# Contraction-split dense projections, GpSimd share of the first step's low parts, and a reordered routing tail

A Trainium2 kernel in raw Bass, reviewed for correctness before it was run.

## The reference

~~~python
import numpy as np
import jax
import jax.numpy as jnp
def _softmax(x, axis=-1):
    return jax.nn.softmax(x, axis=axis)
def _gelu(x):
    return jax.nn.gelu(x, approximate=True)
def _silu(x):
    return jax.nn.silu(x)
def _sigmoid(x):
    return jax.nn.sigmoid(x)
def _layernorm(x, axis=-1, eps=1e-05):
    m = jnp.mean(x, axis=axis, keepdims=True)
    v = jnp.var(x, axis=axis, keepdims=True)
    return (x - m) / jnp.sqrt(v + eps)
def _scatter_add(tgt, idx, src, axis=0):
    return tgt.at[idx].add(src)
def _segment_sum(src, seg, n):
    return jax.ops.segment_sum(src, seg, n)
kernel_name = 'mk_gps_d1_gnn_r16_05cc9f'
def setup_inputs(seed: int=0):
    np.random.seed(seed)
    _w = jnp.asarray
    def _rec_inputs():
        import jax
        import jax.numpy as jnp
        _gk = jax.random.key(seed)
        x = -6.415e-05 + 1 * jax.random.normal(jax.random.fold_in(_gk, 1), (625, 1024), jnp.float32)
        _s = jax.random.randint(jax.random.fold_in(_gk, 2), (10000,), 0, 625, jnp.int32)
        _d = jax.random.randint(jax.random.fold_in(_gk, 3), (10000,), 0, 625, jnp.int32)
        _loop = jnp.arange(625, dtype=jnp.int32)
        src = jnp.concatenate([_s, _d, _loop])
        dst = jnp.concatenate([_d, _s, _loop])
        _o = jnp.argsort(dst, stable=True)
        src = src[_o]
        dst = dst[_o]
        return (x, src, dst)
    x, src, dst = _rec_inputs()
    def _L0_gnn_setup():
        import jax, jax.numpy as jnp
        import numpy as np
        NEG_SLOPE = 0.1
        EPS = 1e-05
        key = jax.random.key(seed)
        k1, k2, k3, k4, k5 = jax.random.split(key, 5)
        N, E, DIN, DOUT = (625, 10000, 1024, 1024)
        x = jax.random.normal(k1, (N, DIN), dtype=jnp.float32)
        W = jax.random.normal(k2, (DIN, DOUT), dtype=jnp.float32) * 0.02
        a = jax.random.normal(k3, (1, 2 * DOUT), dtype=jnp.float32) * 0.02
        src = jax.random.randint(k4, (E,), 0, N, dtype=jnp.int64)
        dst = jax.random.randint(k5, (E,), 0, N, dtype=jnp.int64)
        return {'x': x, 'W': W, 'a': a, 'src': src, 'dst': dst}
    _L0_gnn_all = _L0_gnn_setup()
    _L0_gnn_in = {k: v for k, v in _L0_gnn_all.items() if k in ('W', 'a')}
    del _L0_gnn_all
    def _L0_mix_setup():
        import jax, jax.numpy as jnp
        import numpy as np
        B, N, D, H = (4, 256, 1024, 16)
        HD = D // H
        def _kernel(x):
            return jax.nn.elu(x) + 1.0
        key = jax.random.key(seed)
        k1, k2, k3, k4 = jax.random.split(key, 4)
        x = jax.random.normal(k1, (B, N, D), dtype=jnp.float32)
        w_qkv = jax.random.normal(k2, (3 * D, D), dtype=jnp.float32) * (1.0 / np.sqrt(D))
        w_out = jax.random.normal(k3, (D, D), dtype=jnp.float32) * (1.0 / np.sqrt(D))
        b_out = jax.random.normal(k4, (D,), dtype=jnp.float32) * 0.01
        return {'x': x, 'w_qkv': w_qkv, 'w_out': w_out, 'b_out': b_out}
    _L0_mix_all = _L0_mix_setup()
    _L0_mix_in = {k: v for k, v in _L0_mix_all.items() if k in ('w_qkv', 'w_out', 'b_out')}
    del _L0_mix_all
    def _L0_ffn_setup():
        import jax, jax.numpy as jnp
        import numpy as np
        B, S, H = (4, 128, 1024)
        E, K = (8, 2)
        I_R, I_S = (4 * H, 8 * H)
        CAP_FACTOR = 1.25
        SCALE = 1.0
        key = jax.random.key(seed)
        ks = jax.random.split(key, 9)
        std = 0.02
        return {'x': jax.random.normal(ks[0], (B, S, H), jnp.float32), 'router_w': std * jax.random.normal(ks[1], (E, H), jnp.float32), 'rg': std * jax.random.normal(ks[2], (E, H, I_R), jnp.float32), 'ru': std * jax.random.normal(ks[3], (E, H, I_R), jnp.float32), 'rd': std * jax.random.normal(ks[4], (E, I_R, H), jnp.float32), 'sg': std * jax.random.normal(ks[5], (H, I_S), jnp.float32), 'su': std * jax.random.normal(ks[6], (H, I_S), jnp.float32), 'sd': std * jax.random.normal(ks[7], (I_S, H), jnp.float32)}
    _L0_ffn_all = _L0_ffn_setup()
    _L0_ffn_in = {k: v for k, v in _L0_ffn_all.items() if k in ('router_w', 'rg', 'ru', 'rd', 'sg', 'su', 'sd')}
    del _L0_ffn_all
    return {'x': x, 'src': src, 'dst': dst, 'L0_gnn_W': _L0_gnn_in['W'], 'L0_gnn_a': _L0_gnn_in['a'], 'L0_mix_w_qkv': _L0_mix_in['w_qkv'], 'L0_mix_w_out': _L0_mix_in['w_out'], 'L0_mix_b_out': _L0_mix_in['b_out'], 'L0_ffn_router_w': _L0_ffn_in['router_w'], 'L0_ffn_rg': _L0_ffn_in['rg'], 'L0_ffn_ru': _L0_ffn_in['ru'], 'L0_ffn_rd': _L0_ffn_in['rd'], 'L0_ffn_sg': _L0_ffn_in['sg'], 'L0_ffn_su': _L0_ffn_in['su'], 'L0_ffn_sd': _L0_ffn_in['sd']}
def reference(x, src, dst, L0_gnn_W, L0_gnn_a, L0_mix_w_qkv, L0_mix_w_out, L0_mix_b_out, L0_ffn_router_w, L0_ffn_rg, L0_ffn_ru, L0_ffn_rd, L0_ffn_sg, L0_ffn_su, L0_ffn_sd):
    import jax
    import jax.numpy as jnp
    def _L0_gnn_ref(x, W, a, src, dst):
        import jax, jax.numpy as jnp
        import numpy as np
        NEG_SLOPE = 0.1
        EPS = 1e-05
        N = x.shape[0]
        d = W.shape[1]
        h = x @ W
        a_l, a_r = (a[0, :d], a[0, d:])
        al = h @ a_l
        ar = h @ a_r
        e = jnp.exp(-jax.nn.leaky_relu(al[src] + ar[dst], negative_slope=NEG_SLOPE))
        rowsum = jax.ops.segment_sum(e, src, num_segments=N)
        h_prime = jax.ops.segment_sum(e[:, None] * h[dst], src, num_segments=N)
        h_prime = h_prime / (rowsum[:, None] + EPS)
        return jax.nn.elu(h_prime)
    def _L0_mix_ref(x, w_qkv, w_out, b_out):
        import jax, jax.numpy as jnp
        import numpy as np
        B, N, D, H = (4, 256, 1024, 16)
        HD = D // H
        def _kernel(x):
            return jax.nn.elu(x) + 1.0
        b, n, d = x.shape
        qkv = x @ w_qkv.T
        qkv = qkv.reshape(b, n, 3, H, HD)
        q, k, v = (qkv[:, :, 0], qkv[:, :, 1], qkv[:, :, 2])
        q = _kernel(q)
        k = _kernel(k)
        kv = jnp.einsum('bnhd,bnhm->bhdm', k, v)
        z = 1.0 / (jnp.einsum('bnhd,bhd->bnh', q, k.sum(axis=1)) + 1e-06)
        out = jnp.einsum('bnhd,bhdm,bnh->bnhm', q, kv, z)
        out = out.reshape(b, n, d)
        return out @ w_out.T + b_out
    def _L0_ffn_ref(x, router_w, rg, ru, rd, sg, su, sd):
        import jax, jax.numpy as jnp
        import numpy as np
        B, S, H = (4, 128, 1024)
        E, K = (8, 2)
        I_R, I_S = (4 * H, 8 * H)
        CAP_FACTOR = 1.25
        SCALE = 1.0
        b, s, h = x.shape
        T = b * s
        capacity = max(int(CAP_FACTOR * T / E), 1)
        xf = x.reshape(T, h)
        eps = jnp.finfo(x.dtype).eps
        xn = xf * jax.lax.rsqrt(jnp.mean(xf * xf, axis=-1, keepdims=True) + eps)
        logits = xn @ router_w.T
        probs = jax.nn.softmax(logits, axis=-1)
        topk_p, topk_i = jax.lax.top_k(probs, K)
        rw = topk_p / jnp.sum(topk_p, axis=-1, keepdims=True)
        one_hot = jax.nn.one_hot(topk_i, E, dtype=x.dtype)
        mask = one_hot.sum(1)
        wdense = (one_hot * rw[..., None]).sum(1)
        sel = mask.T.astype(bool)
        order = jnp.argsort(~sel, axis=1, stable=True)
        dispatch = order[:, :capacity]
        count = sel.sum(axis=1)
        valid = (jnp.arange(capacity)[None, :] < count[:, None]).astype(x.dtype)
        xg = xf[dispatch]
        gate = jax.nn.silu(jnp.einsum('ech,ehi->eci', xg, rg))
        up = jnp.einsum('ech,ehi->eci', xg, ru)
        eout = jnp.einsum('eci,eih->ech', gate * up, rd)
        w = jnp.take_along_axis(wdense.T, dispatch, axis=1)
        contrib = eout * (w * valid)[..., None]
        routed = jnp.zeros_like(xf).at[dispatch.reshape(-1)].add(contrib.reshape(-1, h))
        shared = jax.nn.silu(x @ sg) * (x @ su) @ sd
        return shared + SCALE * routed.reshape(b, s, h)
    xn = _layernorm(x, axis=-1)
    x = x + _L0_gnn_ref(xn, L0_gnn_W, L0_gnn_a, src, dst) + _L0_mix_ref(xn[None], L0_mix_w_qkv, L0_mix_w_out, L0_mix_b_out)[0]
    x = x + _L0_ffn_ref(_layernorm(x, axis=-1)[None], L0_ffn_router_w, L0_ffn_rg, L0_ffn_ru, L0_ffn_rd, L0_ffn_sg, L0_ffn_su, L0_ffn_sd)[0]
    return x
_drawn_inputs = setup_inputs
def setup_inputs(seed=0):
    import zlib
    import numpy as np
    out = dict(_drawn_inputs(seed))
    spreads = {}
    factors = {'L0_mix_b_out': 2.704}
    for name, (base, spread) in spreads.items():
        noise = np.random.default_rng([zlib.crc32(name.encode()), seed]).standard_normal(out[name].shape)
        drawn = base * np.exp(spread * noise) if base else spread * noise
        out[name] = jnp.asarray(drawn.astype(out[name].dtype))
    for name, factor in factors.items():
        out[name] = (out[name] * factor).astype(out[name].dtype)
    return out
~~~

## The kernel before

This version passed the check below.

Parts that the change does not touch are left out, as marked.

~~~python
from contextlib import ExitStack
import numpy as np
import concourse.bass as bass
from concourse import mybir
F32 = mybir.dt.float32
F32R = mybir.dt.float32r
BF16 = mybir.dt.bfloat16
F16 = mybir.dt.float16
I32 = mybir.dt.int32
U32 = mybir.dt.uint32
ALU = mybir.AluOpType
ACT = mybir.ActivationFunctionType
AXX = mybir.AxisListType.X
P = 128
N = 625
TP = 125
NT = N // TP
D = 1024
KT = D // P
HALF = 512
E = 8
CAP = int(1.25 * N / E)
GROWS = 112
IR = 4 * D
IS = 8 * D
NE = 20625
U16 = mybir.dt.uint16
EC = NE // P
REST = NE - P * EC
EG = 27
NG = 6
ECP = EG * NG
LOW, HIGH = 16.0, 65536.0
SC = (N + 1) // 2
HW = 314
NP2 = 2 * HW
HALVES = ((0, HW), (HW, HW))
HEADS = 16
HD = 64
PAIRS = HEADS // 2
EPS = 1e-5
RMS_EPS = float(np.finfo(np.float32).eps)
FMAX = float(np.finfo(np.float32).max)
SLOPE = 0.1
Q = 4
RING = 7
UNITS = 33
U = 35
TOGETHER = 2
RAW = 8
BLK = 30
NPROD = 7
STEPS = E * Q
USED0 = RING + 1
ONE = 1
A0, X0, R0 = 0, 2, 6
T_BANK = (A0 + 1, A0)
TB = (5, 6, 7)
TB_Y = (1, 5, 0)
GW = 256
G_K, G_V, G_Q, G_OUT = 4, 8, 12, 16
ACT_CHUNKS = (3, 5, 7, 9, 11, 13, 15, 17, 19, 21, 23, 25)
SLOTS = 7
DVE_ONEHOTS = 2 * EG - len(ACT_CHUNKS)
VW = P + 2
FE_Q = 4 * NT
TRIPLES = ((0, 3), (3, 3), (6, 2))
RANK_BANK, TOK_BANK, LG_BANK = 0, 1, 1
LATE_TOK_BANK = R0
AGG_BANK = (7, 0, 1, 2)
V_BANK = (3, 4, 1, 2, 0)
KV_BANK = (3, 4, 1)
Q_PARTS = ((0, 1), (2,), (3,), ())
Q_BANK = (7, 2, 0, 3, 4, 1)
ATT_BANK = ((4, 1, 7), (2, 0, 3))
F_A11, F_S3, F_S2, F_A12, F_S1, F_A22, F_S4 = range(NPROD)
R_A11, R_A21, R_A22, R_A12 = range(4)
FACTOR_RAW = (R_A11, R_A21, R_A21, R_A12, R_A11, R_A22, R_A12)
SUM_BEFORE = (0, 1, 2, 0, 3, 0, 4)
B11, B21, T1, B22, T2, T3, T4 = range(NPROD)
FACTOR_TOK = (B11, T3, T2, B21, T1, T4, B22)
BLK_HI = (B11, B21, B22, T1, T3, T2, T4)
BLK_LO = (B11, B21, B22, T1, T3, T2, T4)
BANKS = ((X0, X0 + 1, X0 + 2, X0 + 3), (R0, R0 + 1, X0 + 2, X0 + 3))
TO_B, TO_E7, TO_C, TO_D = 1, 2, 3, 4
SPARE = 7
class Order:
    def __init__(self, s, gate, sd, rd, a_bank, seq=tuple(range(NPROD)), banks=BANKS, paired=False):
        self.s, self.gate, self.sd, self.rd = s, gate, sd, rd
        self.a_bank, self.seq, self.banks, self.paired = a_bank, seq, banks, paired
# ... lines 91 to 105 left out
    def block(self, u):
        return u if u <= self.s else u - (NPROD - 4)
    def raw(self, u):
        if self.shared(u):
            i = self.seq[u - self.s]
# ... lines 111 to 114 left out
STEP = Order(s=0, gate=(7, 15), sd=23, rd=25, a_bank=(A0, R0))
FIRST = Order(s=0, sd=7, gate=(9, 17), rd=25, a_bank=(A0, X0), seq=(F_A11, F_A12, F_S3, F_S2, F_S1, F_A22, F_S4),
              banks=((X0, X0 + 1, X0 + 2, X0 + 3), (R0, R0 + 1, X0 + 3, X0 + 2)), paired=True)
LAST = Order(s=24, gate=(0, 8), sd=31, rd=16, a_bank=(A0, X0))
def build(nc, x, src, dst, W, a, w_qkv, w_out, b_out, router_w, rg, ru, rd, sg, su, sd, out):
    ctx = ExitStack()
    sems = {}
    def sem(name):
        if name not in sems:
            sems[name] = ctx.enter_context(nc.semaphore(name))
# ... lines 125 to 184 left out
    C = place("C", [TP, NT, SC, 2], F32)
# ... lines 186 to 229 left out
    KV = place("KV", [P, PAIRS, VW], F32)
# ... lines 231 to 267 left out
    S = [place(f"S{i}", [TP, NT, E // 2, CAP], BF16, at=at) for i, at in enumerate((eout_at, eout_at))]
# ... lines 269 to 285 left out
    PS = [ctx.enter_context(nc.psum_tensor(f"ps{b}", [P, HALF], F32)) for b in range(8)]
    y_rows = nc.dram_tensor("y_rows", [N, D], F32).ap()
    eout_d = nc.dram_tensor("eout_d", [(E + 1) * CAP, D], F32).ap()
# ... lines 289 to 315 left out
    def group_done(engine, g):
        if G_Q <= g < G_OUT:
            engine.wait_ge(sem("q_ps"), 4 * (g - G_Q + 1))
        else:
            engine.wait_ge(sem("proj"), proj_n(g, NT - 1))
    def fill_banks(n):
        return TB if n < 2 * NT else TB[:2]
    def fill_bank(n):
        return turned_y(n - YT0, True) if n >= YT0 else PS[fill_banks(n)[n % len(fill_banks(n))]]
    def tokens_part(hi, lo, n, j):
        t, half = divmod(j, 2)
        s = (slice(None), slice(4 * half, 4 * half + 4), slice(t * TP, (t + 1) * TP))
# ... lines 328 to 334 left out
    YA = [sum(1 if t != 2 or h == 0 else 2 for t in range(NT) for h in range(2)
              if 2 * t + h <= j and not (h == 0 and t > 2)) for j in range(2 * NT)]
    YD = [sum(1 for t in (2, 3, 4) if 2 * t <= j) for j in range(2 * NT)]
    def turned_y(j, whole=False):
        bank = PS[TB_Y[j % 3]]
        return bank if whole else bank[:, 0:4 * TP].rearrange("p (k n) -> p k n", k=4)
    def f32(b):
        return y_in[b][:] if b in y_in else tok_32[b][:]
    def raw_at_(q, b):
        return raw[(q * BLK + b) % RAW]
    def raw_sem(q, b):
        return sem(f"raw_in{(q * BLK + b) % RAW}")
    def raw_full(e, q, b):
        return e * (16 * Q * BLK // RAW) + 16 * ((q * BLK + b) // RAW + 1)
    def weights_part(g, i):
        ks = slice(2 * i, 2 * i + 2)
        return wT_hi[g % 2][:, ks, :], wT_lo[g % 2][:, ks, :], quarter(g)[:, ks, :]
    def quarter(g):
        return wl[g // 2 % 2][:].rearrange("p (k n) -> p k n", k=KT)[:, :, (g % 2) * GW:(g % 2 + 1) * GW]
    block = ctx.enter_context(nc.Block())
    @block.sync
    def _(sp):
        sp.dma_start(src_i[:, 0:EC], src[0:P * EC].rearrange("(p c) -> p c", p=P)).then_inc(sem("src_in"), 16)
        sp.wait_ge(sem("pad_set"), 2)
        sp.dma_start(src_i[0:REST, EC:ECP], src[P * EC:NE].rearrange("(p c) -> p c", p=REST)).then_inc(sem("src_in"), 16)
        sp.wait_ge(sem("src_in"), 32)
        sp.wait_ge(sem("dst_in"), 32)
        for t in range(NT):
            for rows in (slice(0, GROWS), slice(GROWS, TP)):
                sp.dma_start(resid[rows, t, :], x_t[t, rows]).then_inc(sem("x_in"), 16)
        for n, v in enumerate(loads):
# ... lines 366 to 369 left out
        def step(e, q, order=STEP, part=slice(None)):
# ... lines 371 to 377 left out
            for b, v in list(enumerate(blocks))[part]:
                if order is FIRST and b == SPARE:
                    sp.wait_ge(sem("lo_done"), count(e, q, U, U + order.at(F_S2) + 1))
                elif b >= RAW:
                    sp.wait_ge(sem("lo_done"), count(e, q, U, U + order.last_unit[b - RAW] + 1))
                else:
                    sp.wait_ge(sem("lo_done"), count(e, q, U, STEP.last_unit[b - RAW + BLK] + 1))
                sp.dma_start(raw_at_(q, b)[:].rearrange("p (k n) -> p k n", k=v.shape[1]),
                             v).then_inc(raw_sem(q, b), 16)
# ... lines 387 to 400 left out
        SPLIT = (slice(0, GROWS), slice(GROWS, TP))
        for t in range(NT - 1):
            sp.wait_ge(sem("sd_added"), count(E - 1, Q - 1, 2 * NT, 2 * t + 2 + ONE))
            for rows in SPLIT:
                sp.dma_start(out_t[t, rows], resid[rows, t, :]).then_inc(sem("out_stored"), 16)
        for half in range(2):
            c = slice(half * HALF, (half + 1) * HALF)
            sp.wait_ge(sem("sd_added"), count(E - 1, Q - 1, 2 * NT, 2 * (NT - 1) + half + 1 + ONE))
            for rows in SPLIT:
                sp.dma_start(out_t[NT - 1, rows, c], resid[rows, NT - 1, c]).then_inc(sem("out_stored"), 16)
        sp.wait_ge(sem("out_stored"), 2 * 16 * (NT + 1))
    @block.gpsimd
    def _(pool):
        chain = [0]
        def link(ins):
            chain[0] += 1
            ins.then_inc(sem("pool_chain"), 1)
            pool.wait_ge(sem("pool_chain"), chain[0])
        nc.gpsimd.memset(src_i[:, EC:ECP], -2).then_inc(sem("pad_set"), 1)
        nc.gpsimd.memset(dst_i[:, EC:ECP], -2).then_inc(sem("pad_set"), 1)
        nc.gpsimd.iota(iota_h[:], [[1, 640]], base=0, channel_multiplier=0,
                       allow_small_or_imprecise_dtypes=True).then_inc(sem("iota_done"), 1)
        pool.wait_ge(sem("dst_in"), 32)
        pool.dma_start(a_bc[:], a[0, :].partition_broadcast(TP)).then_inc(sem("a_in"), 16)
        pool.dma_start(rw_in[:], router_w).then_inc(sem("rw_in"), 16)
        link(nc.gpsimd.memset(tok_cur[:], 0))
        nc.gpsimd.memset(pos_u[:], 0).then_inc(sem("pos_clear"), 1)
        link(nc.gpsimd.memset(ones[:], 1.0))
        link(nc.gpsimd.affine_select(out=ident[:], in_=ones[:], pattern=[[-1, P]], compare_op=ALU.is_equal,
# ... lines 430 to 441 left out
        link(nc.gpsimd.iota(tok_b[:, :, 1], [[1, NT]], base=0, channel_multiplier=0,
                            allow_small_or_imprecise_dtypes=True))
        nc.gpsimd.memset(rwT[:].bitcast(F32), 0.0).then_inc(sem("const_done"), 1)
        pool.wait_ge(sem("rwT_lo"), 1)
        pool.dma_start(b_bc[:], b_out.partition_broadcast(TP)).then_inc(sem("b_in"), 16)
        pool.wait_ge(sem("b_in"), 16)
        pool.wait_ge(sem("xn_done"), NT)
        for t in range(NT):
            nc.gpsimd.tensor_tensor(resid[:, t, :], resid[:, t, :], b_bc[:], ALU.add).then_inc(sem("biased"), 1)
        pool.wait_ge(sem("agg_ps"), 2 * NT)
        nc.gpsimd.memset(vv[:, :, :, P:VW], 1.0).then_inc(sem("v_ones"), 1)
        pool.wait_ge(sem("tok_done"), 1)
        def gather():
            nc.gpsimd.indirect_dma_start(
                out=xg[:], out_offset=None, in_=y_rows,
                in_offset=bass.IndirectOffsetOnAxis(ap=tok_cur[:, 0:1], axis=0)).then_inc(sem("xg_in"), 16)
        link(nc.gpsimd.tensor_copy(tok_cur[0:CAP, :], tok_u[:, 0:1]))
        gather()
        pool.wait_ge(sem("tok_done"), 3)
        link(nc.gpsimd.memset(eout[:], 0.0))
        pool.sem_inc(sem("eout_clear"), 1)
        def turn_over(e):
            pool.wait_ge(sem("rd_added"), e * (2 * Q) + 2)
            pool.dma_start(eout_d[bass.ds(e * CAP, CAP), :], eout[:]).then_inc(sem("eout_stored"), 16)
            pool.wait_ge(sem("eout_stored"), e * 16 + 16)
            pool.sem_inc(sem("turns"), 1)
            nc.gpsimd.memset(eout[:], 0.0).then_inc(sem("eout_clear"), 1)
        with pool.Fori(0, E - 1) as e:
            turn_over(e)
            pool.wait_ge(sem("t_done"), e * (2 * Q) + 2 * Q)
            pool.sem_inc(sem("turns"), 1)
            nc.gpsimd.tensor_copy(tok_cur[0:CAP, :], tok_u[:, bass.ds(e + 1, 1)]).then_inc(sem("tok_copied"), 1)
            pool.wait_ge(sem("tok_copied"), e + 1)
            pool.sem_inc(sem("turns"), 1)
            gather()
        turn_over(E - 1)
        pool.wait_ge(sem("rd_added"), 2 * Q * E + 2)
        pool.dma_start(eout_d[E * CAP:(E + 1) * CAP, :], eout[:]).then_inc(sem("eout_stored"), 16)
        pool.wait_ge(sem("eout_stored"), 16 * (E + 1))
        for t in range(NT):
            for c in range(2):
                if t >= 2:
                    last = (LAST.s - 2, LAST.s - 1, LAST.s + F_S1, LAST.s + F_A22, LAST.s + F_S4,
                            LAST.s + F_S4)[2 * (t - 2) + c]
                    pool.wait_ge(sem("lo_done"), count(E - 1, Q - 1, U, U + last + 1))
                nc.gpsimd.indirect_dma_start(
                    out=got[c][t][:], out_offset=None, in_=eout_d,
# ... lines 489 to 491 left out
    def _(act):
        def count_group(gr, between):
# ... lines 494 to 507 left out
            for dt in range(NT):
                act.wait_ge(sem("count_done"), gr * NT + dt + 1)
                if dt == 0 and gr >= 2:
                    act.wait_ge(sem("counted"), 2 * (gr - 1))
                nc.scalar.copy(v_int[gr % 2][:, dt, :], PS[dt][0:TP, 0:SC]).then_inc(sem("count_out"), 1)
        def w_hi(g):
            if g % 2 == 0:
                act.wait_ge(sem(f"wl_in{g // 2}"), 16)
            if g == 1:
                act.wait_ge(sem("counted"), 2 * NG)
            if g >= 2:
                act.wait_ge(sem("proj"), proj_n(g - 2, NT - 1))
            nc.scalar.copy(wT_hi[g % 2][:], quarter(g)).then_inc(sem("w_hi"), 1)
        def first_std():
            act.wait_ge(sem("var_done"), 1)
            nc.scalar.activation(rstd[:].unsqueeze(2), mv[:, :, 1:2], ACT.Sqrt).then_inc(sem("std_done"), 1)
        def split_hi(n, part):
            act.wait_ge(sem("turned"), n + 1)
            nc.scalar.copy(part[0], part[2]).then_inc(sem("turned_hi"), 1)
        def w_part(g, i):
            if i == 0:
                act.wait_ge(sem(f"wl_in{g // 2 % 2}"), 16 * (g // 4 + 1))
                group_done(act, g - 2)
            hi, lo, w = weights_part(g, i)
            nc.scalar.copy(hi, w).then_inc(sem("w_hi"), 1)
        def feature_exp(n, parts, cols):
            act.wait_ge(sem("fm_done"), n + 1)
# ... lines 535 to 538 left out
        def factor_hi(e, q, order, i):
# ... lines 540 to 543 left out
            else:
                act.wait_ge(raw_sem(q, r), raw_full(e, q, r))
            act.wait_ge(sem("unit_used"), count(e, q, U, u + 1 - RING + USED0))
            if order is FIRST and i in (F_A22, F_S4):
                act.wait_ge(sem("sums_y"), 4)
                act.wait_ge(sem("block_lo"), 2)
            nc.scalar.copy(c_hi[u % RING][:], raw_at_(q, r)[:]).then_inc(sem("hi_done"), 1)
        act.dma_start(dst_i[:, 0:EC], dst[0:P * EC].rearrange("(p c) -> p c", p=P)).then_inc(sem("dst_in"), 16)
        act.wait_ge(sem("pad_set"), 2)
# ... lines 553 to 561 left out
        act.wait_ge(sem("const_done"), 1)
        nc.scalar.copy(rw_half(0), rw_in[:].rearrange("p (k n) -> p k n", k=KT)).then_inc(sem("rwT_hi"), 1)
        w_hi(1)
        w_hi(2)
        for half in range(2):
            for t in range(NT):
                act.wait_ge(sem("proj"), proj_n(2 * half + 1, t))
                nc.scalar.copy(h[:, t, half * HALF:(half + 1) * HALF], PS[t][0:TP, :]).then_inc(sem("h_out"), 1)
                if half == 1 and t < 4:
                    w_part(G_K, t)
# ... lines 572 to 618 left out
        def copy_y(t):
            for half in range(2):
                act.wait_ge(sem("turned"), YT0 + 2 * t + half + 1)
                ps = turned_y(2 * t + half)
                for late, cols in enumerate(y_columns(t)):
                    if cols and not (half == 0 and late):
                        b = (B11, B21, None, B22)[2 * late + half]
                        nc.scalar.copy(f32(b)[:, :, cols[0]], ps[:, :, cols[1]]).then_inc(sem("y_copied"), 1)
        for t in range(NT):
            act.wait_ge(sem("var_done"), t + 2)
# ... lines 629 to 631 left out
        def block_hi(b):
# ... lines 633 to 637 left out
            else:
                act.wait_ge(sem("sums_y"), {T1: 1, T2: 2, T3: 3, T4: 4}[b])
            nc.scalar.copy(tok_hi[b][:], f32(b)).then_inc(sem("block_hi"), 1)
        def rms_root():
            act.wait_ge(sem("rms_done"), 1)
            nc.scalar.activation(rr["r"][:, 0:NT], rr["ms"][:, 0:NT], ACT.Sqrt).then_inc(sem("rms_sqrt"), 1)
        def logits_out(hf):
            act.wait_ge(sem("lgT_ps"), hf + 1)
            o, w = HALVES[hf]
            nc.scalar.copy(lgT[:, o:o + w], PS[hf][0:2 * E, 0:w]).then_inc(sem("lgT_out"), 1)
        def softmax_exp():
            act.wait_ge(sem("lg_done"), 1)
            nc.scalar.activation(rt["pr"][:], rt["lg"][:], ACT.Exp).then_inc(sem("pr_done"), 1)
        def step(e, q, order=STEP):
            def hi(u):
                if order.shared(u):
                    return factor_hi(e, q, order, order.seq[u - order.s])
                r = order.raw(u)
                act.wait_ge(raw_sem(q, r), raw_full(e, q, r))
                act.wait_ge(sem("unit_used"), count(e, q, U, u + 1 - RING + USED0))
                nc.scalar.copy(c_hi[u % RING][:], raw_at_(q, r)[:]).then_inc(sem("hi_done"), 1 + (U - UNITS) * (u == UNITS - 1))
            def silu_routed(b):
                act.wait_ge(sem("unit_used"), count(e, q, U, order.a_end[b] + USED0))
                act.wait_ge(sem("tlo_done"), count(e, q, 2, ONE))
                nc.scalar.activation(r_h[b][:], PS[order.a_bank[b]][0:CAP, :], ACT.Silu).then_inc(sem("silu_done"), 1)
            def product_done(j, i):
# ... lines 664 to 667 left out
            def seed(j, n):
                a, c, b, d = order.banks[j]
                to = {TO_B: b, TO_C: c, TO_D: d}[n]
                product_done(j, {TO_B: F_A11, TO_C: F_S2, TO_D: F_S1}[n])
                nc.scalar.copy(PS[to][:, 0:HW], PS[a][:, 0:HW]).then_inc(sem("seeded"), 1)
            def keep_e7(j):
                product_done(j, F_S3)
                nc.scalar.copy(s_up[:, j, 0:HW], PS[order.banks[j][3]][:, 0:HW]).then_inc(sem("seeded"), 1)
            def silu_shared(j, hf):
                product_done(j, (F_A12, F_S4)[hf])
                if order is FIRST and j == 0 and hf == 0:
                    act.wait_ge(sem("y_stored"), 2 * 16 * NT)
                nc.scalar.activation(s_gate[:, j, hf * HW:(hf + 1) * HW], PS[order.banks[j][2 + hf]][:, 0:HW],
                                     ACT.Silu).then_inc(sem("silu_done"), 1)
            def shared_seeds(j, *between):
                for f, n in zip((lambda: seed(j, TO_B), lambda: keep_e7(j), lambda: seed(j, TO_C),
                                 lambda: silu_shared(j, 0), lambda: seed(j, TO_D), lambda: silu_shared(j, 1)),
                                between + ((),) * 6):
                    f()
                    for u in n:
                        hi(u)
            def turned_hi(b):
                act.wait_ge(sem("t_done"), count(e, q, 2, b + 1))
                nc.scalar.copy(hT_hi[:, b * 4 * CAP:(b + 1) * 4 * CAP],
                               PS[T_BANK[b]][:, 0:4 * CAP]).then_inc(sem("thi_done"), 1)
            def tokens_hi(half):
                act.wait_ge(sem("xgT_ps"), e * 2 + (half + 1))
                nc.scalar.copy(xgT_hi[:, half * 4 * CAP:(half + 1) * 4 * CAP],
                               PS[A0 + half][:, 0:4 * CAP]).then_inc(sem("xg_hi"), 1)
            if order is LAST:
                for u in range(15):
                    hi(u)
                silu_routed(0)
                for u in range(15, 19):
                    hi(u)
                turned_hi(0)
# ... lines 704 to 790 left out
    def _(dve):
        chain = [0]
        def link(ins):
            chain[0] += 1
            ins.then_inc(sem("dve_chain"), 1)
            dve.wait_ge(sem("dve_chain"), chain[0])
        V = nc.vector
        dve.wait_ge(sem("src_in"), 32)
# ... lines 799 to 809 left out
        def add_digits(gr, part):
            if part == 0:
                dve.wait_ge(sem("count_out"), gr * NT + NT)
            ts = slice(0, 3) if part == 0 else slice(3, NT)
            v = v_int[gr % 2][:].bitcast(U16).rearrange("p t (c two) -> p t c two", two=2)[:, ts]
            if gr == 0:
                V.tensor_copy(C[:, ts], v).then_inc(sem("counted"), 1)
            else:
                dve.wait_ge(sem("counted"), 2 * gr - 1 + part)
                V.tensor_tensor(C[:, ts], C[:, ts], v, ALU.add).then_inc(sem("counted"), 1)
        def w_lo(g):
            dve.wait_ge(sem("w_hi"), g + 1)
            V.tensor_tensor(wT_lo[g % 2][:], quarter(g), wT_hi[g % 2][:].bitcast(F32),
                            ALU.subtract).then_inc(sem("w_lo"), 1)
        def count_group(gr, between):
            for c in range(EG):
                col = gr * EG + c
                slot_free(dve, gr, c)
                V.tensor_scalar(oh_d[slot(gr, c)][:, 0:626], iota_h[:, 0:626], dst_f[:, col:col + 1], None,
                                ALU.is_equal).then_inc(sem("onehot"), 1)
                if c not in ACT_CHUNKS:
                    V.tensor_scalar(oh_s[slot(gr, c)][:, 0:314], iota_h[:, 0:314], src_f[:, col:col + 1],
                                    dig_f[:, col:col + 1], ALU.is_equal, ALU.mult).then_inc(sem("onehot"), 1)
                if c in between:
                    between[c]()
# ... lines 835 to 869 left out
        def first_sums():
            ra, rc, rd_, rb = [raw_at_(0, FIRST.b0 + r)[:] for r in (R_A11, R_A21, R_A22, R_A12)]
            rs = raw_at_(0, SPARE)[:]
            for r in (R_A21, R_A22):
                dve.wait_ge(raw_sem(0, r), raw_full(0, 0, r))
            V.tensor_tensor(rc, ra, rc, ALU.subtract).then_inc(sem("sums"), 1)
            dve.wait_ge(sem("sums"), 1)
            V.tensor_tensor(rs, rd_, rc, ALU.subtract).then_inc(sem("sums"), 1)
            dve.wait_ge(sem("sums"), 2)
            dve.wait_ge(sem("lo_done"), U + 2)
            V.tensor_tensor(ra, rs, ra, ALU.add).then_inc(sem("sums"), 1)
            V.tensor_tensor(rb, rb, rs, ALU.subtract).then_inc(sem("sums"), 1)
        def factor_sum(e, q, order, i):
            b11, b21, b22, b12 = [order.b0 + r for r in (R_A11, R_A21, R_A22, R_A12)]
# ... lines 884 to 1056 left out
        def residual_add(half, t):
            dve.wait_ge(sem("proj"), proj_n(G_OUT + 2 * half + 1, t))
            r = resid[:, t, half * HALF:(half + 1) * HALF]
            V.tensor_tensor(r, PS[t][0:TP, :], r, ALU.add).then_inc(sem("o_out"), 1)
# ... lines 1061 to 1084 left out
        def block_sum(n, to, a, b):
            dve.wait_ge(sem("sums_y"), n - 1)
            V.tensor_tensor(f32(to), f32(a), f32(b), ALU.subtract).then_inc(sem("sums_y"), 1)
        def block_lo(b):
            dve.wait_ge(sem("block_hi"), BLK_HI.index(b) + 1)
            if b not in y_in:
                dve.wait_ge(sem("sums_y"), {B22: 2, T1: 2, T3: 3, T2: 4, T4: 4}[b])
            V.tensor_tensor(tok_lo[b][:], f32(b), tok_hi[b][:].bitcast(F32), ALU.subtract).then_inc(sem("block_lo"), 1)
        def mean_squares():
            link(V.tensor_tensor(rr["ms"][:, 0:NT], rstd[:], rstd[:], ALU.mult))
            link(V.tensor_tensor(rr["ms"][:, 0:NT], rr["ms"][:, 0:NT], mv[:, :, 1], ALU.mult))
            V.tensor_scalar(rr["ms"][:, 0:NT], rr["ms"][:, 0:NT], RMS_EPS, None, ALU.add).then_inc(sem("rms_done"), 1)
        for t in (2, 3, 4):
            dve.wait_ge(sem("turned"), YT0 + 2 * t + 1)
            if t == 2:
                V.memset(f32(B22)[:, :, N - HW:HW], 0.0).then_inc(sem("pad"), 1)
            dve.wait_ge(sem("y_copied"), YA[4])
            cols, part = y_columns(t)[1]
            V.tensor_tensor(f32(T1)[:, :, cols], turned_y(2 * t)[:, :, part], f32(B11)[:, :, cols],
                            ALU.subtract).then_inc(sem("T1_part"), 1)
            if t == 2:
                mean_squares()
            if t == 3:
                block_lo(B11)
        V.tensor_scalar(f32(T1)[:, :, N - HW:HW], f32(B11)[:, :, N - HW:HW], -1.0, None,
# ... lines 1110 to 1115 left out
        T = rt
# ... lines 1117 to 1119 left out
        def choose():
# ... lines 1121 to 1127 left out
            link(V.tensor_reduce(rr["mx"][:, 0:NT], T["lg"][:], AXX, ALU.max))
            V.tensor_tensor(T["lg"][:], T["lg"][:], wide(rr["mx"]), ALU.subtract).then_inc(sem("lg_done"), 1)
        def choose_two():
            dve.wait_ge(sem("pr_done"), 1)
# ... lines 1132 to 1166 left out
        def slot_tokens(part, es):
# ... lines 1168 to 1172 left out
            V.tensor_copy(tok_u[:, es], slot_tok[:, es]).then_inc(sem("tok_done"), 1)
        def kept():
            dve.wait_ge(sem("S_done"), 2)
            dve.wait_ge(sem("pos_clear"), 1)
            link(V.tensor_scalar(T["keep"][:], T["rank"][:], float(CAP), None, ALU.is_lt))
            link(V.tensor_scalar(T["slot"][:], T["rank"][:], float(CAP - 1), None, ALU.min))
            link(V.tensor_tensor(T["slot"][:], T["slot"][:], iotaslot[:].unsqueeze(1).to_broadcast(bc), ALU.add))
        def choice_row(choice):
            for c, (oh, kv_, ps_) in ((choice, (("oh1", "k1", "p1"), ("oh2", "k2", "p2"))[choice]),):
                link(V.tensor_tensor(T["t1"][:], T[oh][:], T["keep"][:], ALU.mult))
                link(V.tensor_reduce(rr[kv_][:, 0:NT], T["t1"][:], AXX, ALU.add))
                link(V.tensor_tensor(T["t2"][:], T[oh][:], T["slot"][:], ALU.mult))
                link(V.tensor_reduce(rr[ps_][:, 0:NT], T["t2"][:], AXX, ALU.add))
                link(V.tensor_copy(pos_u[0:TP, c, 0:NT], rr[ps_][:, 0:NT]))
                link(V.tensor_tensor(rr[kv_][:, 0:NT], rr[kv_][:, 0:NT], rr["den"][:, 0:NT], ALU.mult))
                link(V.tensor_tensor(wts[:, c, 0:NT], rr[kv_][:, 0:NT], T["v8"][:, :, c], ALU.mult))
        dve.sem_inc(sem("rd_added"), 2)
        def routed_add(used, cleared):
            dve.wait_ge(sem("unit_used"), used)
            dve.wait_ge(sem("eout_clear"), cleared)
            for half in range(2):
                r = eout[:, half * HALF:(half + 1) * HALF]
                V.tensor_tensor(r, PS[R0 + half][0:CAP, :], r, ALU.add).then_inc(sem("rd_added"), 1)
        def choice_add(t, c):
            dve.wait_ge(sem(f"g_in{c}_{t}"), 16)
            link(V.scalar_tensor_tensor(out=resid[:, t, :], in0=got[c][t][0:TP, :], scalar=wts[:, c, t:t + 1],
                                        in1=resid[:, t, :], op0=ALU.mult, op1=ALU.add))
        def step(e, q, order=STEP):
            def lo(u):
                if order.shared(u):
                    return factor_lo(e, q, order, order.seq[u - order.s])
                r = order.raw(u)
                dve.wait_ge(sem("hi_done"), count(e, q, U, u + 1))
                V.tensor_tensor(c_lo[u % RING][:], raw_at_(q, r)[:], c_hi[u % RING][:].bitcast(F32),
                                ALU.subtract).then_inc(sem("lo_done"), 1 + (U - UNITS) * (u == UNITS - 1))
            def sums(i):
                factor_sum(e, q, order, i)
            def factors(between=None):
# ... lines 1211 to 1213 left out
                sums(F_S2)
                dve.wait_ge(sem("lo_done"), count(e, q, U, U + order.s + F_A11 + 1))
                sums(F_S1)
                lo(order.s + F_S2)
# ... lines 1218 to 1223 left out
                lo(order.s + F_S4)
            def routed_inner(b):
                dve.wait_ge(sem("silu_done"), count(e, q, 6, order.silu_r + b + 1))
                V.tensor_tensor(r_h[b][:], PS[order.a_bank[b] + 1][0:CAP, :], r_h[b][:], ALU.mult).then_inc(sem("h_done"), 1)
            def shared_up(j):
                a, c, b, d = order.banks[j]
# ... lines 1230 to 1234 left out
                if order is FIRST and j == 0:
                    dve.wait_ge(sem("y_stored"), 2 * 16 * NT)
                V.tensor_tensor(s_up[:, j, HW:NP2], PS[a][:, 0:HW], s_up[:, j, 0:HW], ALU.add).then_inc(sem("s_up"), 1)
                dve.wait_ge(sem("s_up"), count(e, q, 4, 2 * j + 1 + ONE))
                V.tensor_tensor(s_up[:, j, 0:HW], PS[c][:, 0:HW], s_up[:, j, 0:HW], ALU.add).then_inc(sem("s_up"), 1)
            def shared_inner(j):
                dve.wait_ge(sem("silu_done"), count(e, q, 6, order.silus(j, 1)))
                dve.wait_ge(sem("s_up"), count(e, q, 4, 2 * j + 2 + ONE))
                V.tensor_tensor(s_up[:, j, :], s_up[:, j, :], s_gate[:, j, :], ALU.mult).then_inc(sem("sh_mult"), 1)
                dve.wait_ge(sem("sh_mult"), count(e, q, 2, j + 1 + ONE))
                V.tensor_copy(sh_hi[:, j, :], s_up[:, j, :]).then_inc(sem("sh_hi_done"), 1)
                dve.wait_ge(sem("sh_hi_done"), count(e, q, 2, j + 1))
                V.tensor_tensor(sh_lo[:, j, :], s_up[:, j, :], sh_hi[:, j, :].bitcast(F32),
                                ALU.subtract).then_inc(sem("sh_ready"), 1)
            def turned_lo(b):
                s = slice(b * 4 * CAP, (b + 1) * 4 * CAP)
                dve.wait_ge(sem("thi_done"), count(e, q, 2, b + 1))
                V.tensor_tensor(hT_lo[:, s], PS[T_BANK[b]][:, 0:4 * CAP], hT_hi[:, s].bitcast(F32),
                                ALU.subtract).then_inc(sem("tlo_done"), 1)
            def tokens_lo(half):
                s = slice(half * 4 * CAP, (half + 1) * 4 * CAP)
# ... lines 1256 to 1258 left out
            def shared_add(n):
                t, half = divmod(n, 2)
                r = resid[:, t, half * HALF:(half + 1) * HALF]
                dve.wait_ge(sem("sd_done"), count(e, q, 2 * NT, n + 1))
                V.tensor_tensor(r, PS[X0 + n % 4][0:TP, :], r, ALU.add).then_inc(sem("sd_added"), 1)
            cleared = e + (1 if q == 0 else 2)
            if order is LAST:
# ... lines 1266 to 1296 left out
            if order is FIRST:
# ... lines 1298 to 1318 left out
                slot_tokens(1, slice(0, 1))
                shared_inner(1)
                for n in range(0, 8):
                    if n % 2 == 0:
                        lo(9 + n // 2)
                    shared_add(n)
                lo(13)
                tokens_lo(0)
                tokens_lo(1)
                shared_add(8)
                shared_add(9)
                for u in range(14, 23):
                    lo(u)
                    if u == 14:
                        more_slots(0)
                    if u == 16:
                        slot_tokens(2, slice(1, E // 2))
                        more_slots(1)
                    if u == 20:
                        slot_tokens(3, slice(E // 2, E))
                        kept()
                    if u > 20:
                        choice_row(u - 21)
                routed_inner(0)
                for u in range(23, 27):
                    lo(u)
                turned_lo(0)
                for u in range(27, 31):
                    lo(u)
                routed_inner(1)
                lo(31)
                turned_lo(1)
                lo(32)
                return
            factors()
            routed_add(count(e, q, U, USED0), cleared)
            shared_up(0)
# ... lines 1356 to 1368 left out
                lo(u)
            for n in range(2 * NT):
                shared_add(n)
                if n < 3:
                    lo(27 + n)
                if n == 3:
                    routed_inner(1)
                if n == 4:
                    turned_lo(0)
            turned_lo(1)
            for u in range(30, 33):
                lo(u)
        for name in ("h_done", "sh_mult", "sh_ready", "s_up", "tlo_done", "sd_added"):
            dve.sem_inc(sem(name), ONE)
        for q in range(Q):
            step(0, q, FIRST if q == 0 else STEP)
        for e in range(1, E - 1):
            for q in range(Q):
                step(e, q)
        for q in range(Q):
            step(E - 1, q, LAST if q == Q - 1 else STEP)
    @block.tensor
    def _(pe):
        MM = nc.tensor.matmul
        TR = nc.tensor.transpose
        def count_group(gr):
            def chunk_ready(c):
                pe.wait_ge(sem("onehot"), gr * DVE_ONEHOTS + 2 * (c + 1) - sum(a <= c for a in ACT_CHUNKS))
                if c in ACT_CHUNKS:
                    pe.wait_ge(sem("onehot_act"), gr * len(ACT_CHUNKS) + ACT_CHUNKS.index(c) + 1)
            def count_chunk(c, dt):
                m = MM(PS[dt][0:TP, 0:SC], oh_d[slot(gr, c)][:, dt * TP:(dt + 1) * TP], oh_s[slot(gr, c)][:, 0:SC],
# ... lines 1401 to 1417 left out
            count_group(gr)
        def turn_tokens(n, src_, j):
            if n >= len(fill_banks(n)):
                pe.wait_ge(sem("turned_lo"), n + 1 - len(fill_banks(n)))
            for k in range(4):
                c = (4 * (j % 2) + k) * P
                m = TR(fill_bank(n)[:, k * TP:(k + 1) * TP], src_[:, c:c + P], ident[0:TP, 0:TP])
            m.then_inc(sem("turned"), 1)
        def group_ready(g):
            pe.wait_ge(sem("w_lo"), w_parts(g, 3))
        def project(g, t, l_hi, l_lo, bank):
            ts = slice(t * TP, (t + 1) * TP)
            ps = PS[bank][0:TP, (g % 2) * GW:(g % 2 + 1) * GW]
            for k in range(KT):
                MM(ps, l_hi[:, k, ts], wT_hi[g % 2][:, k, :], start=(k == 0), stop=False)
                MM(ps, l_hi[:, k, ts], wT_lo[g % 2][:, k, :], start=False, stop=False)
                m = MM(ps, l_lo[:, k, ts], wT_hi[g % 2][:, k, :], start=False, stop=(k == KT - 1))
            m.then_inc(sem("proj"), 1)
        pe.wait_ge(sem("const_done"), 1)
        for j in range(2 * NT):
            pe.wait_ge(sem("xn_done"), j // 2 + 1)
            turn_tokens(j, xn[:, j // 2, :], j)
        pe.wait_ge(sem("count_out"), NG * NT)
        for g in range(G_K):
            group_ready(g)
            for t in range(NT):
                if g == 0:
                    pe.wait_ge(sem("turned_lo"), 2 * t + 2)
                if g == 2:
# ... lines 1447 to 1779 left out
_INS = ["x", "src", "dst", "L0_gnn_W", "L0_gnn_a", "L0_mix_w_qkv", "L0_mix_w_out", "L0_mix_b_out",
# ... lines 1781 to 1787 left out
def kernel(**inputs):
# ... lines 1789 to 1794 left out
    for name in _INS:
        v = _np.ascontiguousarray(laid_out(name, _np.asarray(inputs[name])))
        arrays[f"in_{name}"] = v
        args.append(nc.dram_tensor(f"in_{name}", v.shape, _mybir.dt.from_np(v.dtype), kind="ExternalInput").ap())
    res = nc.dram_tensor("out_0", (N, D), _mybir.dt.float32, kind="ExternalOutput").ap()
# ... lines 1800 to 1803 left out
~~~

## The change

The K, V, output and GNN projections now split each weight pair along the contraction, so each matmul streams 512 columns and two consecutive groups accumulate into one PSUM bank; the Q groups keep their column split. GpSimd takes over three of the first step's low-part subtractions to relieve the Vector engine. The routed inner product moves ahead of the slot and weight choice, with a `chosen` semaphore guarding the buffers that follow. The initial semaphore offsets are raised earlier, off the critical stretch before the first step.

~~~diff
--- before.py
+++ after.py
@@ -66,8 +66,9 @@
 FE_Q = 4 * NT
 TRIPLES = ((0, 3), (3, 3), (6, 2))
 RANK_BANK, TOK_BANK, LG_BANK = 0, 1, 1
 LATE_TOK_BANK = R0
+POOL_LO = (15, 18, 21)
 AGG_BANK = (7, 0, 1, 2)
 V_BANK = (3, 4, 1, 2, 0)
 KV_BANK = (3, 4, 1)
 Q_PARTS = ((0, 1), (2,), (3,), ())
@@ -347,11 +348,18 @@
     def raw_full(e, q, b):
         return e * (16 * Q * BLK // RAW) + 16 * ((q * BLK + b) // RAW + 1)
     def weights_part(g, i):
         ks = slice(2 * i, 2 * i + 2)
-        return wT_hi[g % 2][:, ks, :], wT_lo[g % 2][:, ks, :], quarter(g)[:, ks, :]
+        if by_columns(g):
+            return wT_hi[g % 2][:, ks, :], wT_lo[g % 2][:, ks, :], quarter(g)[:, ks, :]
+        return flat(wT_hi[g % 2])[:, i, :], flat(wT_lo[g % 2])[:, i, :], quarter(g)[:, i, :]
+    def by_columns(g):
+        return G_Q <= g < G_OUT
+    def flat(buf):
+        return buf[:].rearrange("p (k two) n -> p k (two n)", two=2)
     def quarter(g):
-        return wl[g // 2 % 2][:].rearrange("p (k n) -> p k n", k=KT)[:, :, (g % 2) * GW:(g % 2 + 1) * GW]
+        w = wl[g // 2 % 2][:].rearrange("p (k n) -> p k n", k=KT)
+        return w[:, :, (g % 2) * GW:(g % 2 + 1) * GW] if by_columns(g) else w[:, g % 2 * 4:g % 2 * 4 + 4, :]
     block = ctx.enter_context(nc.Block())
     @block.sync
     def _(sp):
         sp.dma_start(src_i[:, 0:EC], src[0:P * EC].rearrange("(p c) -> p c", p=P)).then_inc(sem("src_in"), 16)
@@ -456,8 +464,12 @@
                 out=xg[:], out_offset=None, in_=y_rows,
                 in_offset=bass.IndirectOffsetOnAxis(ap=tok_cur[:, 0:1], axis=0)).then_inc(sem("xg_in"), 16)
         link(nc.gpsimd.tensor_copy(tok_cur[0:CAP, :], tok_u[:, 0:1]))
         gather()
+        for u in POOL_LO:
+            pool.wait_ge(sem("hi_done"), count(0, 0, U, u + 1))
+            nc.gpsimd.tensor_tensor(c_lo[u % RING][:], raw_at_(0, FIRST.raw(u))[:], c_hi[u % RING][:].bitcast(F32),
+                                    ALU.subtract).then_inc(sem("pool_lo"), 1)
         pool.wait_ge(sem("tok_done"), 3)
         link(nc.gpsimd.memset(eout[:], 0.0))
         pool.sem_inc(sem("eout_clear"), 1)
         def turn_over(e):
@@ -516,9 +528,9 @@
             if g == 1:
                 act.wait_ge(sem("counted"), 2 * NG)
             if g >= 2:
                 act.wait_ge(sem("proj"), proj_n(g - 2, NT - 1))
-            nc.scalar.copy(wT_hi[g % 2][:], quarter(g)).then_inc(sem("w_hi"), 1)
+            nc.scalar.copy(flat(wT_hi[g % 2]), quarter(g)).then_inc(sem("w_hi"), 1)
         def first_std():
             act.wait_ge(sem("var_done"), 1)
             nc.scalar.activation(rstd[:].unsqueeze(2), mv[:, :, 1:2], ACT.Sqrt).then_inc(sem("std_done"), 1)
         def split_hi(n, part):
@@ -687,8 +699,10 @@
                     for u in n:
                         hi(u)
             def turned_hi(b):
                 act.wait_ge(sem("t_done"), count(e, q, 2, b + 1))
+                if order is FIRST:
+                    act.wait_ge(sem("chosen"), 1)
                 nc.scalar.copy(hT_hi[:, b * 4 * CAP:(b + 1) * 4 * CAP],
                                PS[T_BANK[b]][:, 0:4 * CAP]).then_inc(sem("thi_done"), 1)
             def tokens_hi(half):
                 act.wait_ge(sem("xgT_ps"), e * 2 + (half + 1))
@@ -818,9 +832,9 @@
                 dve.wait_ge(sem("counted"), 2 * gr - 1 + part)
                 V.tensor_tensor(C[:, ts], C[:, ts], v, ALU.add).then_inc(sem("counted"), 1)
         def w_lo(g):
             dve.wait_ge(sem("w_hi"), g + 1)
-            V.tensor_tensor(wT_lo[g % 2][:], quarter(g), wT_hi[g % 2][:].bitcast(F32),
+            V.tensor_tensor(flat(wT_lo[g % 2]), quarter(g), flat(wT_hi[g % 2]).bitcast(F32),
                             ALU.subtract).then_inc(sem("w_lo"), 1)
         def count_group(gr, between):
             for c in range(EG):
                 col = gr * EG + c
@@ -1093,8 +1107,11 @@
         def mean_squares():
             link(V.tensor_tensor(rr["ms"][:, 0:NT], rstd[:], rstd[:], ALU.mult))
             link(V.tensor_tensor(rr["ms"][:, 0:NT], rr["ms"][:, 0:NT], mv[:, :, 1], ALU.mult))
             V.tensor_scalar(rr["ms"][:, 0:NT], rr["ms"][:, 0:NT], RMS_EPS, None, ALU.add).then_inc(sem("rms_done"), 1)
+        dve.sem_inc(sem("rd_added"), 2)
+        for name in ("h_done", "sh_mult", "sh_ready", "s_up", "tlo_done", "sd_added"):
+            dve.sem_inc(sem(name), ONE)
         for t in (2, 3, 4):
             dve.wait_ge(sem("turned"), YT0 + 2 * t + 1)
             if t == 2:
                 V.memset(f32(B22)[:, :, N - HW:HW], 0.0).then_inc(sem("pad"), 1)
@@ -1185,9 +1202,8 @@
                 link(V.tensor_reduce(rr[ps_][:, 0:NT], T["t2"][:], AXX, ALU.add))
                 link(V.tensor_copy(pos_u[0:TP, c, 0:NT], rr[ps_][:, 0:NT]))
                 link(V.tensor_tensor(rr[kv_][:, 0:NT], rr[kv_][:, 0:NT], rr["den"][:, 0:NT], ALU.mult))
                 link(V.tensor_tensor(wts[:, c, 0:NT], rr[kv_][:, 0:NT], T["v8"][:, :, c], ALU.mult))
-        dve.sem_inc(sem("rd_added"), 2)
         def routed_add(used, cleared):
             dve.wait_ge(sem("unit_used"), used)
             dve.wait_ge(sem("eout_clear"), cleared)
             for half in range(2):
@@ -1327,21 +1343,29 @@
                 tokens_lo(1)
                 shared_add(8)
                 shared_add(9)
                 for u in range(14, 23):
-                    lo(u)
+                    if u in POOL_LO:
+                        dve.wait_ge(sem("pool_lo"), POOL_LO.index(u) + 1)
+                        dve.wait_ge(sem("lo_done"), count(e, q, U, U + u))
+                        dve.sem_inc(sem("lo_done"), 1)
+                    else:
+                        lo(u)
                     if u == 14:
                         more_slots(0)
                     if u == 16:
                         slot_tokens(2, slice(1, E // 2))
                         more_slots(1)
                     if u == 20:
                         slot_tokens(3, slice(E // 2, E))
-                        kept()
-                    if u > 20:
-                        choice_row(u - 21)
-                routed_inner(0)
-                for u in range(23, 27):
+                        routed_inner(0)
+                kept()
+                choice_row(0)
+                lo(23)
+                choice_row(1)
+                dve.wait_ge(sem("dve_chain"), chain[0])
+                dve.sem_inc(sem("chosen"), 1)
+                for u in range(24, 27):
                     lo(u)
                 turned_lo(0)
                 for u in range(27, 31):
                     lo(u)
@@ -1377,10 +1401,8 @@
                     turned_lo(0)
             turned_lo(1)
             for u in range(30, 33):
                 lo(u)
-        for name in ("h_done", "sh_mult", "sh_ready", "s_up", "tlo_done", "sd_added"):
-            dve.sem_inc(sem(name), ONE)
         for q in range(Q):
             step(0, q, FIRST if q == 0 else STEP)
         for e in range(1, E - 1):
             for q in range(Q):
@@ -1426,13 +1448,15 @@
         def group_ready(g):
             pe.wait_ge(sem("w_lo"), w_parts(g, 3))
         def project(g, t, l_hi, l_lo, bank):
             ts = slice(t * TP, (t + 1) * TP)
-            ps = PS[bank][0:TP, (g % 2) * GW:(g % 2 + 1) * GW]
-            for k in range(KT):
-                MM(ps, l_hi[:, k, ts], wT_hi[g % 2][:, k, :], start=(k == 0), stop=False)
-                MM(ps, l_hi[:, k, ts], wT_lo[g % 2][:, k, :], start=False, stop=False)
-                m = MM(ps, l_lo[:, k, ts], wT_hi[g % 2][:, k, :], start=False, stop=(k == KT - 1))
+            ps = PS[bank][0:TP, :]
+            hi, lo = flat(wT_hi[g % 2]), flat(wT_lo[g % 2])
+            for i in range(4):
+                k = g % 2 * 4 + i
+                MM(ps, l_hi[:, k, ts], hi[:, i, :], start=(k == 0), stop=False)
+                MM(ps, l_hi[:, k, ts], lo[:, i, :], start=False, stop=False)
+                m = MM(ps, l_lo[:, k, ts], hi[:, i, :], start=False, stop=(k == KT - 1))
             m.then_inc(sem("proj"), 1)
         pe.wait_ge(sem("const_done"), 1)
         for j in range(2 * NT):
             pe.wait_ge(sem("xn_done"), j // 2 + 1)
~~~

## The check

The check is the build for the chip, then a run in the instruction-level simulator with its race detector on. The run must end, and the outputs must be finite and agree with the reference within bounds. The ways it can end:

A. it passes
B. a data race: two accesses to the same memory (SBUF, PSUM or DRAM) that nothing orders, a PSUM bank conflict among them
C. a semaphore race: a wait that different increments can meet, or an increment or clear that is not ordered with a wait and can change what the wait sees
D. deadlock or hang: instructions wait on each other for ever, whether the build finds the cycle, the simulator stops, or the run times out
E. NaN or inf turns up in an output or on the way
F. wrong values: finite, but they differ from the reference by more than the check allows
G. a read of memory that was never written or still holds another tile's data, or an access out of bounds
H. the build refuses the kernel: no space, an operand or instruction that the hardware rules do not allow, or a check of the builder such as low-precision accumulation
I. the chip stops the program with an error

## The review, before the run

**Projection (least trusted, because some readers are not shown).** `flat` views `[P, 8, 256]` as `[P, 4, 512]`, and `quarter(g)` gives `[P, 4, 512]` outside Q, so `w_hi`, `w_lo` and `weights_part` agree in shape. `flat(...)[:, i, :]` covers the same bytes as the old `ks` slice. With `k = g % 2 * 4 + i`, `start=(k == 0)` fires once, in the even group. The odd group adds, and `stop` comes at k = 7. The output is 512 fp32, exactly one bank.

Between an even and an odd group nothing may issue a start into that bank. The old code already parked the even group's columns there, and the fill banks (5, 6, 7) lie outside banks 0..4.

The visible readers wait for the odd group: the `h` copy on `proj_n(2 * half + 1, t)` and `residual_add` on `proj_n(G_OUT + 2 * half + 1, t)`. The K-feature and V readers are hidden. `FE_Q = 4 * NT` could mean one feature per 256-column group. A reader that took the even group's half early would now see partial sums. Q counts `q_ps` by column and is deliberately excluded by `by_columns`, which suggests the consumers were considered.

**GpSimd low parts.** GpSimd waits `hi_done >= u + 1`. That transitively covers the raw DMA and the freeing of ring slot u - 7, since ACT waited on `raw_sem` and `unit_used`. The next writer of `c_lo[u % RING]` and the next DMA into raw are behind `lo_done`. The Vector engine raises that only after `pool_lo` reaches `POOL_LO.index(u) + 1`.

For u = 15 it also waits `lo_done >= 35 + 15 = 50`, which is the initial 35 plus units 0..14. The sequencer increment therefore cannot overtake an engine increment. Units 18 and 21 work the same way. The operands are all in SBUF. A GpSimd output in the low part's matmul dtype is a small build risk.

**GpSimd progress.** The first gather is issued before the new loop, so `tokens_lo` can finish. The loop needs only `hi_done` 16, 19 and 22, and the Vector engine waited on the same values before. `eout` is still cleared after `tok_done` 3, and its first consumer on the Vector engine is in the following step.

**`routed_inner(0)` after unit 20.** FIRST has gate (9, 17), so the first gate should end at 17 units. `silu_routed(0)` then needs low parts 0..16. Even hi(27) needs only 21 used units, so low parts to 20 suffice and no cycle appears. `slot_tokens(3)` has already read its bank.

**`chosen`.** `turned_hi` in FIRST now waits for it, and it follows `choice_row(1)`. The Vector engine needs hi(23) first. hi(23) needs 17 used units, the same point at which `silu_routed(0)` may run. `turned_hi(0)` additionally needs the Vector product and the PE transposes. ACT would have to issue it before hi(23) to deadlock. ACT's FIRST list is hidden, but the Vector order (`turned_lo(0)` after low part 26) and LAST's pattern (four hi calls in between) speak against that.

`turned_lo` follows the choice on the same engine, and every `link` waits. `r_h` was already written by ACT without any order against the choice, so moving the product exposes no new alias there.

**Early offsets.** The `rd_added` and `ONE` increments move ahead of the `t in (2, 3, 4)` loop. The first shared product still needs `tok_lo[B11]`, whose `block_lo` comes at t = 3, after the Vector read of bank 5 at t = 2. F_S3 needs T3, which is later still. ACT seeds bank 5 after its own `copy_y`. `turn_over(0)` waits `rd_added >= 2` but sits behind `tok_done` 3. Totals are unchanged.

**Numerics.** The same hi/lo products are summed in a different arrangement, so the error class is unchanged. No new storage is read before it is written.

Chances: A 73%, B 6%, C 3%, D 5%, E 1%, F 8%, G 1%, H 2%, I 1%.
Forecast: A.

## The result

The version passed the check. It also gave the right result on a Trainium2 chip.

## An earlier try

An earlier version of this change failed with a semaphore race:

~~~text
SemaphoreRace: DVE (I-5843) increments semaphore 108:lo_done from 50 to 51 and is not ordered after SP (I-318)'s wait for it >= 50, which can be met by DVE (I-5839) (incremented it to 50) and also by this update: on hardware the wait may pass after either.
~~~

From that version to this one:

~~~diff
--- before.py
+++ after.py
@@ -1340,33 +1340,35 @@
                     shared_add(n)
                 lo(13)
                 tokens_lo(0)
                 tokens_lo(1)
                 shared_add(8)
                 shared_add(9)
                 for u in range(14, 23):
                     if u in POOL_LO:
                         dve.wait_ge(sem("pool_lo"), POOL_LO.index(u) + 1)
+                        dve.wait_ge(sem("lo_done"), count(e, q, U, U + u))
                         dve.sem_inc(sem("lo_done"), 1)
                     else:
                         lo(u)
                     if u == 14:
                         more_slots(0)
                     if u == 16:
                         slot_tokens(2, slice(1, E // 2))
                         more_slots(1)
                     if u == 20:
                         slot_tokens(3, slice(E // 2, E))
                         routed_inner(0)
                 kept()
                 choice_row(0)
                 lo(23)
                 choice_row(1)
+                dve.wait_ge(sem("dve_chain"), chain[0])
                 dve.sem_inc(sem("chosen"), 1)
                 for u in range(24, 27):
                     lo(u)
                 turned_lo(0)
                 for u in range(27, 31):
                     lo(u)
                 routed_inner(1)
                 lo(31)
                 turned_lo(1)
~~~

## Which parts matter

Each of these was run through the same check:

- the change without its part at lines 460 to 520 (from `pool.wait_ge(sem("tok_done"), 3)`) of the kernel before: deadlocked ("DeadlockException: Deadlock detected! / simulate(): machine quiescent with 42 timeline(s) still parked — deadlock: /   core 0 I-13389: parked on DeviceAcquire { device: Engine { engine: PE, component: WAIT_STAGE }, role: OTHER, parts: DeviceParts { mask: 65535, mode: 0 } }")
- the change without its part at lines 1331 to 1343 (from `lo(u)`) of the kernel before: failed with a data race ("RaceCondition: Single-core race (core 0) / WRITE(c_lo1_104) without proper synchronization with prior op WRITE(c_lo1_104) which is DVE instruction #706, but this WRITE is only synchronized with DVE instructions through #701. / Prior Instruction I-5843 : DVE TensorTensor wait:S[hi_done]>=16 out=[dt.float32r@c_lo1_104_set:[[1024, 128], [1, 1024]]] in=[dt.float32@raw4_62_set:[[1024, 128], [1, 1024]], dt.float32@c_hi1_103_set:[[1024, 128], [1, 1024]]] op=AluOpType.subtract  update:S[lo_done]++1")
- the change without its part at lines 1381 to 1434 (from `for name in ("h_done", "sh_mult", "sh_ready", "s_up", "tlo_done", "sd_`) of the kernel before: failed with a data race ("RaceCondition: Single-core race (core 0) / READ(s_up_109) without proper synchronization with prior op WRITE(s_up_109) which is DVE instruction #676, but this READ is only synchronized with DVE instructions through #674. / Prior Instruction I-5787 : DVE TensorTensor wait:S[s_up]>=3 out=[dt.float32@s_up_109_set:[[1256, 128], [1, 628]]] in=[dt.float32@s_up_109_set:[[1256, 128], [1, 628]], dt.float32@s_gate_108_set:[[1256, 128], [1, 628]]] op=AluOpType.mult  update:S[sh_mult]++1")

## Why

**The three units handed to GpSimd.** `POOL_LO` takes units 15, 18 and 21. GpSimd writes `c_lo[u % RING]` and raises `pool_lo`. The Vector engine then raises `lo_done` on its behalf, so the waiters on `lo_done`, the SP loads among them, still count one semaphore in unit order.

- Before it writes, GpSimd waits `hi_done` for `u + 1`. On ACT, `hi(u)` raises that only after `raw_sem` and `unit_used`, so the raw data is in and the ring slot is free.
- The Vector engine waits `pool_lo` before its increment, so anything that waits for the count this increment completes follows the GpSimd write.

**The increment made by the sequencer.** The earlier try decides this place. It had the `pool_lo` wait but not `dve.wait_ge(sem("lo_done"), count(e, q, U, U + u))`. `sem_inc` is not tied to the completion of the previous Vector subtraction. For unit 15 the value before it should be 35 + 15 = 50.

Without the wait, the bare increment could itself supply 50, ahead of the completion that should have. SP's wait for 50 could then pass while a subtraction was still running, and SP's load may overwrite the raw block it reads. The tool named exactly this pair: "from 50 to 51", and SP's wait "for it >= 50". With the wait, 50 is reached by the engine increment first, and the sequencer adds the 51st. The same line serves units 18 and 21.

**The pairing of the two sides.** Two runs with a part left out show that neither half stands alone.

- Without the Vector side, Vector and GpSimd both write unit 15. The report fits: `hi_done>=16`, `c_lo1`, and 15 % 7 = 1. It is a write against a write. That part also held the moved tail and the increment of `chosen`, so the run does not test the GpSimd pairing alone.
- Without lines 460 to 520 nothing raises `pool_lo`. The Vector wait for `pool_lo` 1 comes before its `lo_done` increment for unit 15, so later work needing that count cannot proceed. The run deadlocked; the printed PE entry is one of 42 parked. That part also held the `flat` form of the `w_hi` copy, so the run does not test the GpSimd loop alone.

**The moved routing tail.** Before, `kept()` and both `choice_row` calls preceded `routed_inner(0)`, so `h_done`, and through it `t_done`, implied that the choice had finished. Now the product comes first and that implication is gone. `act.wait_ge(sem("chosen"), 1)` in `turned_hi` puts it back. The Vector engine raises `chosen` after `choice_row(1)`, whose last `link` already waits. The added `dve_chain` wait repeats that wait on the lines shown, and no run isolates it.

A deadlock would follow if ACT issued `turned_hi(0)` before `hi(23)`, because `lo(23)` precedes the increment of `chosen`. The passing run excludes that. Which bytes `chosen` protects lies in left-out placement lines, and a run without it alone was not run.

**The initial offsets.** They must be raised exactly once. The third run kept the later loop beside the new early one. `sh_mult` then had two offsets, so the wait for `j + 1 + ONE` = 2 at j = 0 could pass before the multiply. The reported unsynchronised read of `s_up`, after a multiply that updates `sh_mult`, matches this. The old `project` was also restored there, so that run says nothing separate about the projection.

**The projection.** `start=(k == 0)` opens the bank in the even group, and the odd group adds k = 4..7 to all 512 columns. A second start at k = 4 would discard half the sum; this was not run. The visible readers wait for the odd group, and `flat` and `quarter` agree on `[P, 4, 512]`. Only the passing result covers the readers in left-out lines.

## On a chip

This version also gave the right result on a Trainium2 chip. That result alone would not rule out a race like the earlier try's: the Trainium skill's "PSUM — Partial Sum Buffer" page says a sequencer-only instruction waits for earlier work to be dispatched, not completed, so the bad order depends on timing. No chip run of the earlier try is shown.

## The review in hindsight

The forecast was right. The deciding step was "For u = 15 it also waits `lo_done >= 35 + 15 = 50`", followed by "The sequencer increment therefore cannot overtake an engine increment." The earlier try failed at that value, with a wait for 50 and an increment from 50 to 51, when the line was missing.

The review also found the correct ownership chain through `hi_done`, `pool_lo` and `lo_done`, and checked an ACT order that would make `chosen` deadlock.

One real gap is in the `chosen` paragraph. It argued that `r_h` gains no new alias, but did not state the ordering that was lost: formerly `h_done` and `t_done` implied the choice was complete, and moving `routed_inner(0)` ahead removed that. The visible order of `choice_row`, `routed_inner` and `turned_hi` shows it. The least-trusted place, the projection, proved sound.

## What to carry to other kernels

When one engine raises a shared counter by a sequencer increment for work done on another, wait for that work; and where the counter's previous increment is an engine increment that may still be in flight, put a wait for the counter's previous value or an explicit drain before the increment too, because a sequencer increment can overtake an engine increment still in flight. When an offset increment is moved, check that the old one is gone: one count too many can let a wait pass before its producer. When work moves ahead of a step whose completion it used to imply, look for consumers that relied on that implication and give them their own semaphore.
